# A change to a kernel

A Trainium2 kernel in Tile for eight cores. Each change is traced through the code before it is run; then its result is given, and at the end why.

## The inputs

From the reference program:

~~~python
kernel_name = 'mk_conv_preact_d1_conv_nchw256_e681e6'
_drawn_inputs = setup_float32
def setup_float32(seed: int = 0):
    np.random.seed(seed)
    _w = jnp.asarray
    def _rec_inputs():
        import jax
        import jax.numpy as jnp
        _gk = jax.random.key(0)
        x = 1.508e-05 + 1 * jax.random.normal(jax.random.fold_in(_gk, 1), (4, 256, 256, 256), jnp.float32)
        return x
    x = _rec_inputs()
    def _L0_conv_setup():
        import jax, jax.numpy as jnp
        import numpy as np
        N = 4
        C = 256
        H = 256
        W = 256
        P = 32
        W_GRAD = 0.5
        W_ACT = 0.5
        PROP = 0.5
        def _grad_mag(x):
            n, c, h, w = x.shape
            xf = x.reshape(n * c, 1, h, w)
            gx = jnp.array([[[[-1.0, 0.0, 1.0]]]], dtype=x.dtype)
            gy = jnp.array([[[[-1.0], [0.0], [1.0]]]], dtype=x.dtype)
            dn = ('NCHW', 'OIHW', 'NCHW')
            ex = jax.lax.conv_general_dilated(xf, gx, (1, 1), ((0, 0), (1, 1)), dimension_numbers=dn)
            ey = jax.lax.conv_general_dilated(xf, gy, (1, 1), ((1, 1), (0, 0)), dimension_numbers=dn)
            return (jnp.abs(ex) + jnp.abs(ey)).reshape(n, c, h, w)
        key = jax.random.key(0)
        x = jax.random.normal(key, (N, C, H, W), dtype=jnp.float32)
        return {'x': x}
    _L0_conv_all = _L0_conv_setup()
    _L0_conv_in = {k: v for k, v in _L0_conv_all.items() if k in ()}
    del _L0_conv_all
    return {
        "x": x,
    }
def setup_float32(seed=0):
    import zlib
    import numpy as np
    out = dict(_drawn_inputs(seed))
    spreads = {}
    factors = {}
    for name, (base, spread) in spreads.items():
        noise = np.random.default_rng([zlib.crc32(name.encode()), seed]).standard_normal(out[name].shape)
        drawn = base * np.exp(spread * noise) if base else spread * noise
        out[name] = jnp.asarray(drawn.astype(out[name].dtype))
    for name, factor in factors.items():
        out[name] = (out[name] * factor).astype(out[name].dtype)
    return out
def setup_inputs():
    return {k: jnp.asarray(v).astype(jnp.bfloat16) for k, v in setup_float32(0).items()}
~~~

## The kernel

This version passes the check below.

~~~python
from contextlib import ExitStack
import numpy as np
from concourse import mybir, bass
from concourse.libnrt import get_dma_mask_from_physical, PhysicalAddress, logical_to_physical_core_id
BF = mybir.dt.bfloat16
F32 = mybir.dt.float32
OP = mybir.AluOpType
AF = mybir.ActivationFunctionType
AX = mybir.AxisListType
ET = mybir.EngineType
N, C, H, W = 4, 256, 256, 256
NCORE = 8
SLOTS = 4
NRING = 3
NEL = 8 * H * W
TINY = -1e-37
def input_shard_spec():
    return {}
def _consts():
    p = np.arange(128)
    c, hs = p // 16, p % 16
    h2, c2, pr2 = p // 64, (p // 8) % 8, p % 8
    cols = {}
    m64 = np.arange(64)
    pair = ((c[:, None] == m64 // 8) & ((hs // 2)[:, None] == m64 % 8)).astype(np.float32)
    cols["pair"] = pair
    cols["pos"] = 0.5 * pair
    cols["neg"] = -0.5 * pair
    cols["sht"] = ((p[:, None] == p[None, :] - 1) & (hs[None, :] != 0)).astype(np.float32)
    cols["shb"] = ((p[:, None] == p[None, :] + 1) & (hs[None, :] != 15)).astype(np.float32)
    for h in range(2):
        cols[f"exp{h}"] = (
            (h2[:, None] == h) & (c2[:, None] == c[None, :]) & (pr2[:, None] == (hs // 2)[None, :])
        ).astype(np.float32)
    cols["idx"] = np.broadcast_to(np.arange(256, dtype=np.float32), (128, 256)).copy()
    nb = sum(v.shape[1] for v in cols.values())
    cols["edge"] = np.stack([hs == 0, hs == 15], 1).astype(np.float32)
    cols["dsel"] = ((h2 * 8 + c2)[:, None] == np.arange(16)[None, :]).astype(np.float32)
    cols["prsel"] = (pr2[:, None] == np.arange(8)[None, :]).astype(np.float32)
    cols["rep8"] = ((p[:, None] < 8) & (p[:, None] == pr2[None, :])).astype(np.float32)
    off, o = {}, 0
    for k, v in cols.items():
        off[k] = (o, o + v.shape[1])
        o += v.shape[1]
    arr = np.concatenate(list(cols.values()), 1).astype(np.float32)
    cab = np.zeros((8, 128, 2), np.float32)
    for r in range(8):
        for q in range(2):
            cab[r, :, q] = 32 * r + 16 * q + 8 * h2 + c2
    return arr, off, nb, cab
def kernel(tc, ins, outs):
    nc = tc.nc
    x, out = ins["x"], outs[0]
    groups = [list(range(8))]
    arr, off, nb, cab = _consts()
    cbt = nc.inline_tensor(arr[:, :nb].astype(mybir.dt.np(BF)), name="cbt")
    cft = nc.inline_tensor(np.ascontiguousarray(arr[:, nb:]), name="cft")
    cabt = nc.inline_tensor(cab, name="cabt")
    pid = nc.sync.partition_id()
    with ExitStack() as es:
        P = lambda name, bufs: es.enter_context(tc.sbuf_pool(name=name, bufs=bufs))
        PS = lambda name, bufs: es.enter_context(tc.psum_pool(name=name, bufs=bufs))
        cp = P("cp", 1)
        xp = P("xp", 8)
        mp = P("mp", 2)
        rp = P("rp", NRING)
        sp = P("sp", 2)
        kp = P("kp", 2)
        psA, psX, psM, psR = PS("psA", 2), PS("psX", 2), PS("psM", 2), PS("psR", 2)
        es.enter_context(tc.manual_schedule())
        def load(n, s):
            xt = xp.tile([128, 16, W], BF, name="xt")
            nc.sync.dma_start(
                out=xt[:].rearrange("p r w -> p (r w)"),
                in_=x[n, bass.ds(pid * 32 + 8 * s, 8)].rearrange("c (hs r) w -> (c hs) (r w)", r=16),
            )
            return xt
        xts = {0: [load(0, s) for s in range(2)]}
        cb = cp.tile([128, nb], BF, name="cb")
        nc.scalar.dma_start(out=cb[:], in_=cbt[:, :])
        cf = cp.tile([128, arr.shape[1] - nb], F32, name="cf")
        nc.scalar.dma_start(out=cf[:], in_=cft[:, :])
        cabs = cp.tile([128, 2], F32, name="cabs")
        nc.sync.dma_start(out=cabs[:], in_=cabt[bass.ds(pid, 1), :, :].rearrange("a p q -> (a p) q"))
        xts[0] += [load(0, s) for s in range(2, 4)]
        xts[1] = [load(1, s) for s in range(4)]
        B = lambda k: cb[:, off[k][0]:off[k][1]]
        Fc = lambda k: cf[:, off[k][0] - nb:off[k][1] - nb]
        inv = cp.tile([128, 128], F32, name="inv")
        nc.gpsimd.memset(inv[:], 1.0 / NEL)
        warm = cp.tile([128, 1], F32, name="warm")
        nc.scalar.activation(warm[:], inv[:, 0:1], AF.Sqrt)
        tie = cp.tile([128, 2, 256], BF, name="tie")
        for q in range(2):
            nc.vector.tensor_scalar(tie[:, q, :], B("idx"), cabs[:, q:q + 1], TINY, OP.is_lt, OP.mult)
        junk = cp.tile([128, 16 * W], BF, name="junk")
        sums = []
        for q in range(2):
            t = cp.tile([128, 4], F32, name=f"sums{q}")
            nc.gpsimd.memset(t[:], 0.0)
            sums.append(t)
        def mmseq(seq):
            for o, wk, r, st, sp_ in seq:
                nc.tensor.matmul(o, B(wk), r, start=st, stop=sp_, skip_group_check=True)
        def zipped(a, b):
            r = []
            for i in range(max(len(a), len(b))):
                r += a[i:i + 1] + b[i:i + 1]
            mmseq(r)
        def scores(n):
            st = {"sv": []}
            mine = kp.tile([8, 2, 128], F32, name="mine")
            pr = []
            for q in range(2):
                pr.append(dict(
                    acc=psA.tile([128, 2, W], F32, name="acc"), xs=psX.tile([128, 2, W], F32, name="xs"),
                    xsb=kp.tile([128, 2, W], F32, name="xsb"), sums=sums[q]))
            half = lambda s: (64 * (s % 2), 64 * (s % 2) + 64)
            def sq(s):
                nc.scalar.activation(junk[:], xts[n][s][:].rearrange("p r w -> p (r w)"), AF.Square,
                                     accum_out=pr[s // 2]["sums"][:, 2 + s % 2:3 + s % 2])
            def xc(s):
                lo, hi = half(s)
                d = pr[s // 2]
                nc.scalar.activation(d["xsb"][lo:hi], d["xs"][lo:hi], AF.Copy, accum_out=d["sums"][lo:hi, s % 2:s % 2 + 1])
            def xs_mm(s):
                lo, hi = half(s)
                return [(pr[s // 2]["xs"][lo:hi], "pair", xts[n][s][:, 2 * j:2 * j + 2, :], j == 0, j == 7) for j in range(8)]
            def mx(s):
                xt = xts[n][s]
                t = mp.tile([128, 16, W], BF, name="m")
                nc.vector.tensor_tensor(t[:, :, 0:254], xt[:, :, 0:254], xt[:, :, 2:256], OP.max)
                lo, hi = half(s)
                A = pr[s // 2]["acc"][lo:hi]
                return [(A[:, :, 1:255], "pair", t[:, 2 * j:2 * j + 2, 0:254], j == 0, False) for j in range(8)]
            def my(s):
                xt = xts[n][s]
                t = mp.tile([128, 16, W], BF, name="m")
                nc.vector.tensor_tensor(t[:, 1:15, :], xt[:, 0:14, :], xt[:, 2:16, :], OP.max)
                lo, hi = half(s)
                A = pr[s // 2]["acc"][lo:hi]
                return [(A, "pair", t[:, 1 + 2 * j:3 + 2 * j, :], False, False) for j in range(7)]
            def stats_mm(q):
                d = pr[q]
                stp = psM.tile([128, 512], F32, name="psm")
                nc.tensor.matmul(stp[:, 0:4], inv[:], d["sums"][:], start=True, stop=True)
                d["stp"] = stp
            def stats(q):
                d = pr[q]
                mv = kp.tile([128, 4], F32, name="mv")
                nc.vector.tensor_copy(mv[:], d["stp"][:, 0:4])
                em = kp.tile([128, 2, 2], F32, name="em")
                nc.vector.tensor_tensor(em[:], mv[:, 0:2].unsqueeze(2).broadcast_to([128, 2, 2]),
                                        Fc("edge").unsqueeze(1).broadcast_to([128, 2, 2]), OP.mult)
                nv = kp.tile([128, 2], F32, name="nv")
                nc.vector.tensor_tensor(nv[:], mv[:, 0:2], mv[:, 0:2], OP.mult)
                nc.vector.tensor_tensor(nv[:], mv[:, 2:4], nv[:], OP.subtract)
                nc.vector.tensor_scalar(nv[:], nv[:], 0.0, 1e-5, OP.max, OP.add)
                d["mv"], d["em"], d["nv"] = mv, em, nv
            def shift(s):
                shp = psM.tile([128, 512], F32, name="psm")
                xt = xts[n][s]
                nc.tensor.matmul(shp[:, 0:256], B("sht"), xt[:, 15, :], start=True, stop=True)
                nc.tensor.matmul(shp[:, 256:512], B("shb"), xt[:, 0, :], start=True, stop=True)
                return shp
            def halo(s, shp):
                d = pr[s // 2]
                hal = sp.tile([128, 2, W], BF, name="hal")
                for e in range(2):
                    nc.scalar.activation(hal[:, e, :], shp[:, 256 * e:256 * e + 256], AF.Identity,
                                         bias=d["em"][:, s % 2, e:e + 1])
                return hal
            def sqrt(q):
                d = pr[q]
                sd = kp.tile([128, 2], F32, name="sd")
                nc.scalar.activation(sd[:], d["nv"][:], AF.Sqrt)
                d["sd"] = sd
            def ed(s, hal):
                xt = xts[n][s]
                t = sp.tile([128, 2, W], BF, name="ed")
                nc.vector.tensor_tensor(t[:], hal[:], xt[:, 1:15:13, :], OP.max)
                lo, hi = half(s)
                A = pr[s // 2]["acc"][lo:hi]
                return [(A, "pair", t[:], False, False), (A, "pos", xt[:, 0:16:15, :], False, False),
                        (A, "neg", hal[:], False, False)]
            def mm(s):
                xt = xts[n][s]
                t = mp.tile([128, 16, W], BF, name="m")
                nc.vector.tensor_scalar(t[:], xt[:], pr[s // 2]["mv"][:, s % 2:s % 2 + 1], None, OP.max)
                lo, hi = half(s)
                A = pr[s // 2]["acc"][lo:hi]
                return ([(A, "pair", t[:, 2 * j:2 * j + 2, :], False, False) for j in range(8)]
                        + [(A[:, :, 0:256:255], "pair", t[:, 2 * j:2 * j + 2, 1:255:253], False, j == 7) for j in range(8)])
            def pretail(q):
                d = pr[q]
                mv = d["mv"]
                sv = kp.tile([128, 2, 3], F32, name=f"sv{q}")
                m16 = sp.tile([128, 2], BF, name="m16")
                nc.vector.tensor_copy(m16[:], mv[:, 0:2])
                nc.vector.tensor_copy(sv[:, :, 0], m16[:])
                nc.vector.reciprocal(sv[:, :, 1], d["sd"][:])
                nc.vector.scalar_tensor_tensor(sv[:, :, 2], mv[:, 0:2], -1.0, sv[:, :, 1], OP.mult, OP.mult)
                st["sv"].append(sv)
                mP = sp.tile([128, 2], F32, name="mP")
                for h in range(2):
                    nc.vector.tensor_copy(mP[64 * h:64 * h + 64, :], sv[64 * h:64 * h + 64, h, 0:2])
                xsb = d["xsb"]
                r2 = sp.tile([128, 8], F32, name="r2")
                nc.vector.tensor_reduce(r2[:], xsb[:].rearrange("p a (k w) -> p k a w", k=8), AX.XY, OP.add)
                f = sp.tile([128, 2, 9], F32, name="f")
                m16x = sp.tile([128, 3], F32, name="m16x")
                nc.vector.tensor_scalar(m16x[:, 0:1], mP[:, 0:1], 16.0, None, OP.mult)
                nc.vector.tensor_scalar(m16x[:, 1:2], mP[:, 0:1], 1024.0, None, OP.mult)
                nc.vector.tensor_scalar(m16x[:, 2:3], mP[:, 1:2], 2.0, None, OP.mult)
                nc.vector.tensor_tensor(f[:, :, 1:8], xsb[:, :, 31:224:32], xsb[:, :, 32:225:32], OP.subtract)
                nc.vector.tensor_scalar(f[:, :, 0:1], xsb[:, :, 0:1], -1.0, m16x[:, 0:1], OP.mult, OP.add)
                nc.vector.tensor_scalar(f[:, :, 8:9], xsb[:, :, 255:256], m16x[:, 0:1], None, OP.subtract)
                dd = sp.tile([128, 9], F32, name="d")
                nc.vector.tensor_tensor(dd[:], f[:, 0, :], f[:, 1, :], OP.add)
                hb = sp.tile([128, 8], F32, name="hb")
                nc.vector.tensor_tensor(hb[:], dd[:, 0:8], dd[:, 1:9], OP.subtract)
                t1 = sp.tile([128, 8], F32, name="t1")
                nc.vector.scalar_tensor_tensor(t1[:], r2[:], -5.0, hb[:], OP.mult, OP.subtract)
                nc.vector.tensor_scalar(t1[:], t1[:], m16x[:, 1:2], mP[:, 1:2], OP.subtract, OP.mult)
                d["t1"], d["m16x"] = t1, m16x
            def tail(q):
                d = pr[q]
                r1 = sp.tile([128, 8], F32, name="r1")
                nc.vector.tensor_reduce(r1[:], d["acc"][:].rearrange("p a (k w) -> p k a w", k=8), AX.XY, OP.add)
                S = kp.tile([128, 8], F32, name=f"S{q}")
                nc.vector.scalar_tensor_tensor(S[:], r1[:], d["m16x"][:, 2:3], d["t1"][:], OP.mult, OP.add)
                st[f"S{q}"] = S
                rd = sp.tile([128, 16, 8], F32, name="rd")
                nc.vector.tensor_tensor(
                    rd[:], S[:].unsqueeze(1).broadcast_to([128, 16, 8]),
                    Fc("dsel").unsqueeze(2).broadcast_to([128, 16, 8]), OP.mult)
                gp = psM.tile([128, 512], F32, name="psm")
                nc.tensor.matmul(gp[0:8, 0:128], Fc("prsel"), rd[:].rearrange("p a b -> p (a b)"), start=True, stop=True)
                nc.scalar.copy(mine[:, q, :], gp[0:8, 0:128])
            sq(0)
            mmseq(xs_mm(0))
            xc(0)
            g_x0 = mx(0)
            g_y0 = my(0)
            sq(1)
            zipped(g_x0, xs_mm(1))
            mmseq(g_y0)
            xc(1)
            g_x1 = mx(1)
            g_y1 = my(1)
            sq(2)
            zipped(g_x1, xs_mm(2))
            xc(2)
            stats_mm(0)
            mmseq(g_y1)
            stats(0)
            sh0, sh1 = shift(0), shift(1)
            hal0, hal1 = halo(0, sh0), halo(1, sh1)
            sqrt(0)
            sq(3)
            g_x2 = mx(2)
            g_y2 = my(2)
            zipped(g_x2, xs_mm(3))
            xc(3)
            stats_mm(1)
            g_e0 = ed(0, hal0)
            g_m0 = mm(0)
            mmseq(g_y2)
            mmseq(g_e0 + g_m0)
            g_e1 = ed(1, hal1)
            g_m1 = mm(1)
            mmseq(g_e1)
            stats(1)
            sh2, sh3 = shift(2), shift(3)
            hal2, hal3 = halo(2, sh2), halo(3, sh3)
            sqrt(1)
            g_x3 = mx(3)
            mmseq(g_m1)
            g_y3 = my(3)
            mmseq(g_x3)
            g_e2 = ed(2, hal2)
            g_m2 = mm(2)
            mmseq(g_y3)
            mmseq(g_e2)
            g_e3 = ed(3, hal3)
            g_m3 = mm(3)
            zipped(g_e3 + g_m3, g_m2)
            pretail(0)
            pretail(1)
            tail(0)
            tail(1)
            st["mine"] = mine
            return st
        def exchange(st):
            every = cp.tile([8, NCORE, 256], F32, name=f"every")
            with tc.collective(replica_groups=groups, shared_outs=[every[:]], sems=1) as cc:
                (rs,) = cc.sems
                inc = cc.remote_dma_broadcast_einops(
                    every[:], st["mine"][:].rearrange("p a b -> p (a b)"), remote_sem=rs, repeat="R p f -> S p R f")
                cc.wait_inc(rs, inc, acquire=[every[:]])
            st["every"] = every
        def apply(n, st):
            ev = st["every"][:].rearrange("p r (c k) -> p k (r c)", k=8)
            cnt = kp.tile([128, 2, 8], F32, name="cnt")
            jr = sp.tile([128, 256], BF, name="jr")
            for k2 in range(4):
                R = psR.tile([128, 2, 256], F32, name="R")
                nc.tensor.matmul(R[:], Fc("rep8")[0:8, :], ev[:, 2 * k2:2 * k2 + 2, :], start=True, stop=True)
                for kk in range(2):
                    k = 2 * k2 + kk
                    for q in range(2):
                        nc.vector.scalar_tensor_tensor(
                            jr[:], R[:, kk, :], st[f"S{q}"][:, k:k + 1], tie[:, q, :],
                            OP.subtract, OP.is_gt, accum_out=cnt[:, q, k:k + 1])
            mk = kp.tile([128, 2, 8], BF, name="mk")
            nc.vector.tensor_scalar(mk[:], cnt[:], 127.5, None, OP.is_lt)
            for s in range(SLOTS):
                q, h = s // 2, s % 2
                sv = st["sv"][q]
                ep = psM.tile([128, 512], F32, name="psm")
                nc.tensor.matmul(ep[:, 0:8], B(f"exp{h}"), mk[:, q, :], start=True, stop=True)
                ab = sp.tile([128, 2, 8], F32, name="ab")
                nc.vector.tensor_scalar(ab[:, 0, :], ep[:, 0:8], sv[:, h, 1:2], 1.0, OP.mult, OP.add)
                nc.vector.tensor_scalar(ab[:, 1, :], ep[:, 0:8], sv[:, h, 2:3], None, OP.mult)
                xt = xts[n][s]
                for k in range(8):
                    v = xt[:, :, 32 * k:32 * k + 32]
                    nc.vector.tensor_scalar(v, v, ab[:, 0, k:k + 1], ab[:, 1, k:k + 1], OP.mult, OP.add)
        def own_store(n, s):
            nc.sync.dma_start(
                out=out[n, 8 * s:8 * s + 8].rearrange("c (hs r) w -> (c hs) (r w)", r=16),
                in_=xts[n][s][:].rearrange("p r w -> p (r w)"), cond=(pid == 0))
        def round_(n, s, hf):
            recv = rp.tile([128, 7, 8 * W], BF, name="recv")
            src = xts[n][s]
            k = 8 * n + 2 * s + hf
            with tc.collective(replica_groups=groups, shared_outs=[recv[:]], sems=1,
                               alternate_barrier_sems=True, stream=f"ring{k % NRING}") as cc:
                (rs,) = cc.sems
                for arm in tc.SwitchCoreId([ET.Pool], n=128):
                    r = arm.logical % 8
                    base = arm.logical - r
                    if r == 0:
                        cc.wait_entry_barrier(synchronizes=[])
                        tot = sum(
                            bin(get_dma_mask_from_physical(logical_to_physical_core_id(base + t), int(arm))).count("1")
                            for t in range(1, 8))
                        cc.wait_inc(rs, tot, acquire=[recv[:]])
                    else:
                        tp = logical_to_physical_core_id(base)
                        pa = PhysicalAddress.from_phys(tp)
                        cc.remote_dma(
                            recv[:, r - 1, :], src[:, 8 * hf:8 * hf + 8, :].rearrange("p r w -> p (r w)"),
                            remote_sem=rs, pid=pa.pnc, routing_id=pa.rid,
                            dma_engine_mask=get_dma_mask_from_physical(int(arm), tp))
            ov = out[n].rearrange("(r s c) (hs f rr) w -> r s f (c hs) (rr w)", r=8, s=4, hs=16, f=2)
            nc.sync.dma_start(
                out=ov[1:8, s, hf].rearrange("r p e -> p r e"), in_=recv[:], cond=(pid == 0))
        sts = {0: scores(0)}
        exchange(sts[0])
        apply(0, sts[0])
        for n in range(N):
            if n + 1 < N:
                sts[n + 1] = scores(n + 1) if n == 0 else sts[n + 1]
            nxt = []
            for s in range(SLOTS):
                own_store(n, s)
                round_(n, s, 0)
                round_(n, s, 1)
                if n + 2 < N:
                    nxt.append(load(n + 2, s))
                if s == 1 and n + 1 < N:
                    exchange(sts[n + 1])
                    apply(n + 1, sts[n + 1])
            if n + 2 < N:
                xts[n + 2] = nxt
                sts[n + 2] = scores(n + 2)
~~~

## The check

Each version is built for the chip and then run in the instruction-level simulator with its race detector on. The run must end, and the outputs must be finite and agree with the reference within bounds. A version can fail by a data race, a semaphore race, a deadlock, NaN or inf, wrong values, a read of memory that it has not written, or a refusal by the build. The simulator fills memory that was never written with NaN and refuses most reads of bytes that still belong to an earlier tile. Tile gives a tile its slot at its first write; tiles of one tag take their slots in the order in which the code first writes them, while other ready work may be reordered; a deadlock over slots is found when the kernel is built. The race detector takes semaphore waits and drains, with what follows from them, as order. Queue order serves between TensorE's matmuls and transposes, except in the row-tile case below; on another engine it does not order a compute instruction's write after an earlier compute instruction's read, whatever the distance. It also counts as data races, when nothing orders them, two engines on one PSUM bank and 32-partition quadrant, reads included; two matmuls from different row tiles of one tiling mode into one bank and quadrant; and two Pool instructions in which different Q7 cores both read or both write the same 16 partitions, the cores being counted from each operand's start partition. A wait on an engine's compute instruction covers its earlier compute instructions. Most reads of SBUF or PSUM bytes last written under another tensor's name are refused, padding included.

## Change 1, to the kernel above

~~~diff
--- before.py
+++ after.py
@@ -12,6 +12,7 @@
 NCORE = 8
 SLOTS = 4
 NRING = 3
+NWARM = 12
 NEL = 8 * H * W
 TINY = -1e-37
 def input_shard_spec():
@@ -28,6 +29,7 @@
     cols["neg"] = -0.5 * pair
     cols["sht"] = ((p[:, None] == p[None, :] - 1) & (hs[None, :] != 0)).astype(np.float32)
     cols["shb"] = ((p[:, None] == p[None, :] + 1) & (hs[None, :] != 15)).astype(np.float32)
+    nb1 = sum(v.shape[1] for v in cols.values())
     for h in range(2):
         cols[f"exp{h}"] = (
             (h2[:, None] == h) & (c2[:, None] == c[None, :]) & (pr2[:, None] == (hs // 2)[None, :])
@@ -38,6 +40,10 @@
     cols["dsel"] = ((h2 * 8 + c2)[:, None] == np.arange(16)[None, :]).astype(np.float32)
     cols["prsel"] = (pr2[:, None] == np.arange(8)[None, :]).astype(np.float32)
     cols["rep8"] = ((p[:, None] < 8) & (p[:, None] == pr2[None, :])).astype(np.float32)
+    eye = np.eye(128, dtype=np.float32)
+    cols["i25"], cols["ihp"], cols["ihn"] = -2.5 * eye, 0.5 * eye, -0.5 * eye
+    k8 = np.arange(8)
+    cols["cvec"] = np.broadcast_to(1024.0 + 32.0 * ((k8 == 0) | (k8 == 7)), (128, 8)).astype(np.float32)
     off, o = {}, 0
     for k, v in cols.items():
         off[k] = (o, o + v.shape[1])
@@ -47,13 +53,15 @@
     for r in range(8):
         for q in range(2):
             cab[r, :, q] = 32 * r + 16 * q + 8 * h2 + c2
-    return arr, off, nb, cab
+    return arr, off, nb1, nb, cab
 def kernel(tc, ins, outs):
     nc = tc.nc
     x, out = ins["x"], outs[0]
     groups = [list(range(8))]
-    arr, off, nb, cab = _consts()
-    cbt = nc.inline_tensor(arr[:, :nb].astype(mybir.dt.np(BF)), name="cbt")
+    arr, off, nb1, nb, cab = _consts()
+    bfa = arr[:, :nb].astype(mybir.dt.np(BF))
+    cbt = nc.inline_tensor(np.ascontiguousarray(bfa[:, :nb1]), name="cbt")
+    cbt2 = nc.inline_tensor(np.ascontiguousarray(bfa[:, nb1:]), name="cbt2")
     cft = nc.inline_tensor(np.ascontiguousarray(arr[:, nb:]), name="cft")
     cabt = nc.inline_tensor(cab, name="cabt")
     pid = nc.sync.partition_id()
@@ -64,6 +72,7 @@
         xp = P("xp", 8)
         mp = P("mp", 2)
         rp = P("rp", NRING)
+        gp_ = P("gp", 1)
         sp = P("sp", 2)
         kp = P("kp", 2)
         psA, psX, psM, psR = PS("psA", 2), PS("psX", 2), PS("psM", 2), PS("psR", 2)
@@ -73,26 +82,32 @@
             nc.sync.dma_start(
                 out=xt[:].rearrange("p r w -> p (r w)"),
                 in_=x[n, bass.ds(pid * 32 + 8 * s, 8)].rearrange("c (hs r) w -> (c hs) (r w)", r=16),
+                cond=None if n < 2 else (pid != 0),
             )
             return xt
-        xts = {0: [load(0, s) for s in range(2)]}
-        cb = cp.tile([128, nb], BF, name="cb")
-        nc.scalar.dma_start(out=cb[:], in_=cbt[:, :])
-        cf = cp.tile([128, arr.shape[1] - nb], F32, name="cf")
-        nc.scalar.dma_start(out=cf[:], in_=cft[:, :])
-        cabs = cp.tile([128, 2], F32, name="cabs")
-        nc.sync.dma_start(out=cabs[:], in_=cabt[bass.ds(pid, 1), :, :].rearrange("a p q -> (a p) q"))
-        xts[0] += [load(0, s) for s in range(2, 4)]
-        xts[1] = [load(1, s) for s in range(4)]
-        B = lambda k: cb[:, off[k][0]:off[k][1]]
-        Fc = lambda k: cf[:, off[k][0] - nb:off[k][1] - nb]
+        wz = cp.tile([128, 512], BF, name="wz")
+        nc.gpsimd.memset(wz[:], 1.0)
         inv = cp.tile([128, 128], F32, name="inv")
         nc.gpsimd.memset(inv[:], 1.0 / NEL)
         warm = cp.tile([128, 1], F32, name="warm")
         nc.scalar.activation(warm[:], inv[:, 0:1], AF.Sqrt)
+        cb = cp.tile([128, nb1], BF, name="cb")
+        nc.scalar.dma_start(out=cb[:], in_=cbt[:, :])
+        xts = {0: [load(0, s) for s in range(4)]}
+        cf = cp.tile([128, arr.shape[1] - nb], F32, name="cf")
+        nc.sync.dma_start(out=cf[:], in_=cft[:, :])
+        xts[1] = [load(1, s) for s in range(2)]
+        cb2 = cp.tile([128, nb - nb1], BF, name="cb2")
+        nc.sync.dma_start(out=cb2[:], in_=cbt2[:, :])
+        cabs = cp.tile([128, 2], F32, name="cabs")
+        nc.sync.dma_start(out=cabs[:], in_=cabt[bass.ds(pid, 1), :, :].rearrange("a p q -> (a p) q"))
+        xts[1] += [load(1, s) for s in range(2, 4)]
+        B = lambda k: cb[:, off[k][0]:off[k][1]] if off[k][1] <= nb1 else cb2[:, off[k][0] - nb1:off[k][1] - nb1]
+        Fc = lambda k: cf[:, off[k][0] - nb:off[k][1] - nb]
+        wps = psR.tile([128, 2, 256], F32, name="R")
+        for i in range(NWARM):
+            nc.tensor.matmul(wps[0:64], wz[:, 0:64], wz[:], start=True, stop=True)
         tie = cp.tile([128, 2, 256], BF, name="tie")
-        for q in range(2):
-            nc.vector.tensor_scalar(tie[:, q, :], B("idx"), cabs[:, q:q + 1], TINY, OP.is_lt, OP.mult)
         junk = cp.tile([128, 16 * W], BF, name="junk")
         sums = []
         for q in range(2):
@@ -191,44 +206,39 @@
                 A = pr[s // 2]["acc"][lo:hi]
                 return ([(A, "pair", t[:, 2 * j:2 * j + 2, :], False, False) for j in range(8)]
                         + [(A[:, :, 0:256:255], "pair", t[:, 2 * j:2 * j + 2, 1:255:253], False, j == 7) for j in range(8)])
+            def patch_sums(q):
+                A, xsb = pr[q]["acc"], pr[q]["xsb"]
+                blk = lambda t: t[:].rearrange("p a (k w) -> p a k w", k=8)
+                for o, wk, r in (
+                    (A[:], "i25", xsb[:]),
+                    (blk(A)[:, :, :, 0:32:31], "ihp", blk(xsb)[:, :, :, 0:32:31]),
+                    (A[:, :, 32:225:32], "ihn", xsb[:, :, 31:224:32]),
+                    (A[:, :, 31:224:32], "ihn", xsb[:, :, 32:225:32]),
+                ):
+                    nc.tensor.matmul(o, Fc(wk), r, start=False, stop=False, skip_group_check=True)
             def pretail(q):
                 d = pr[q]
                 mv = d["mv"]
-                sv = kp.tile([128, 2, 3], F32, name=f"sv{q}")
+                sv = kp.tile([128, 2, 4], F32, name=f"sv{q}")
                 m16 = sp.tile([128, 2], BF, name="m16")
                 nc.vector.tensor_copy(m16[:], mv[:, 0:2])
-                nc.vector.tensor_copy(sv[:, :, 0], m16[:])
-                nc.vector.reciprocal(sv[:, :, 1], d["sd"][:])
-                nc.vector.scalar_tensor_tensor(sv[:, :, 2], mv[:, 0:2], -1.0, sv[:, :, 1], OP.mult, OP.mult)
+                nc.vector.reciprocal(sv[:, :, 0], d["sd"][:])
+                nc.vector.scalar_tensor_tensor(sv[:, :, 1], mv[:, 0:2], -1.0, sv[:, :, 0], OP.mult, OP.mult)
+                nc.vector.scalar_tensor_tensor(sv[:, :, 2], m16[:], -1.0, sv[:, :, 0], OP.mult, OP.mult)
+                nc.vector.tensor_scalar(sv[:, :, 3], sv[:, :, 0], 2.0, None, OP.mult)
                 st["sv"].append(sv)
-                mP = sp.tile([128, 2], F32, name="mP")
+                mP = kp.tile([128, 2], F32, name="mP")
                 for h in range(2):
-                    nc.vector.tensor_copy(mP[64 * h:64 * h + 64, :], sv[64 * h:64 * h + 64, h, 0:2])
-                xsb = d["xsb"]
-                r2 = sp.tile([128, 8], F32, name="r2")
-                nc.vector.tensor_reduce(r2[:], xsb[:].rearrange("p a (k w) -> p k a w", k=8), AX.XY, OP.add)
-                f = sp.tile([128, 2, 9], F32, name="f")
-                m16x = sp.tile([128, 3], F32, name="m16x")
-                nc.vector.tensor_scalar(m16x[:, 0:1], mP[:, 0:1], 16.0, None, OP.mult)
-                nc.vector.tensor_scalar(m16x[:, 1:2], mP[:, 0:1], 1024.0, None, OP.mult)
-                nc.vector.tensor_scalar(m16x[:, 2:3], mP[:, 1:2], 2.0, None, OP.mult)
-                nc.vector.tensor_tensor(f[:, :, 1:8], xsb[:, :, 31:224:32], xsb[:, :, 32:225:32], OP.subtract)
-                nc.vector.tensor_scalar(f[:, :, 0:1], xsb[:, :, 0:1], -1.0, m16x[:, 0:1], OP.mult, OP.add)
-                nc.vector.tensor_scalar(f[:, :, 8:9], xsb[:, :, 255:256], m16x[:, 0:1], None, OP.subtract)
-                dd = sp.tile([128, 9], F32, name="d")
-                nc.vector.tensor_tensor(dd[:], f[:, 0, :], f[:, 1, :], OP.add)
-                hb = sp.tile([128, 8], F32, name="hb")
-                nc.vector.tensor_tensor(hb[:], dd[:, 0:8], dd[:, 1:9], OP.subtract)
-                t1 = sp.tile([128, 8], F32, name="t1")
-                nc.vector.scalar_tensor_tensor(t1[:], r2[:], -5.0, hb[:], OP.mult, OP.subtract)
-                nc.vector.tensor_scalar(t1[:], t1[:], m16x[:, 1:2], mP[:, 1:2], OP.subtract, OP.mult)
-                d["t1"], d["m16x"] = t1, m16x
+                    nc.vector.tensor_copy(mP[64 * h:64 * h + 64, :], sv[64 * h:64 * h + 64, h, 2:4])
+                t1 = kp.tile([128, 8], F32, name="t1")
+                nc.vector.tensor_scalar(t1[:], Fc("cvec"), mP[:, 0:1], None, OP.mult)
+                d["t1"], d["mP"] = t1, mP
             def tail(q):
                 d = pr[q]
                 r1 = sp.tile([128, 8], F32, name="r1")
                 nc.vector.tensor_reduce(r1[:], d["acc"][:].rearrange("p a (k w) -> p k a w", k=8), AX.XY, OP.add)
                 S = kp.tile([128, 8], F32, name=f"S{q}")
-                nc.vector.scalar_tensor_tensor(S[:], r1[:], d["m16x"][:, 2:3], d["t1"][:], OP.mult, OP.add)
+                nc.vector.scalar_tensor_tensor(S[:], r1[:], d["mP"][:, 1:2], d["t1"][:], OP.mult, OP.add)
                 st[f"S{q}"] = S
                 rd = sp.tile([128, 16, 8], F32, name="rd")
                 nc.vector.tensor_tensor(
@@ -240,52 +250,50 @@
             sq(0)
             mmseq(xs_mm(0))
             xc(0)
-            g_x0 = mx(0)
-            g_y0 = my(0)
+            mmseq(mx(0))
+            g = my(0)
             sq(1)
-            zipped(g_x0, xs_mm(1))
-            mmseq(g_y0)
+            zipped(xs_mm(1), g)
             xc(1)
-            g_x1 = mx(1)
-            g_y1 = my(1)
-            sq(2)
-            zipped(g_x1, xs_mm(2))
-            xc(2)
             stats_mm(0)
-            mmseq(g_y1)
+            g = mx(1)
+            sq_early = n > 0
+            if sq_early:
+                sq(2)
+            zipped(xs_mm(2), g)
+            mmseq(my(1))
             stats(0)
             sh0, sh1 = shift(0), shift(1)
             hal0, hal1 = halo(0, sh0), halo(1, sh1)
             sqrt(0)
+            if not sq_early:
+                sq(2)
+            xc(2)
             sq(3)
-            g_x2 = mx(2)
-            g_y2 = my(2)
-            zipped(g_x2, xs_mm(3))
+            zipped(xs_mm(3), mx(2))
             xc(3)
+            mmseq(my(2))
+            patch_sums(0)
+            g = ed(0, hal0)
+            mmseq(g + mm(0))
+            g = ed(1, hal1)
+            mmseq(g + mm(1))
+            pretail(0)
+            mmseq(mx(3))
             stats_mm(1)
-            g_e0 = ed(0, hal0)
-            g_m0 = mm(0)
-            mmseq(g_y2)
-            mmseq(g_e0 + g_m0)
-            g_e1 = ed(1, hal1)
-            g_m1 = mm(1)
-            mmseq(g_e1)
+            mmseq(my(3))
             stats(1)
             sh2, sh3 = shift(2), shift(3)
             hal2, hal3 = halo(2, sh2), halo(3, sh3)
             sqrt(1)
-            g_x3 = mx(3)
-            mmseq(g_m1)
-            g_y3 = my(3)
-            mmseq(g_x3)
-            g_e2 = ed(2, hal2)
-            g_m2 = mm(2)
-            mmseq(g_y3)
-            mmseq(g_e2)
-            g_e3 = ed(3, hal3)
-            g_m3 = mm(3)
-            zipped(g_e3 + g_m3, g_m2)
-            pretail(0)
+            patch_sums(1)
+            if n == 0:
+                for q in range(2):
+                    nc.vector.tensor_scalar(tie[:, q, :], B("idx"), cabs[:, q:q + 1], TINY, OP.is_lt, OP.mult)
+            g = ed(2, hal2)
+            mmseq(g + mm(2))
+            g = ed(3, hal3)
+            mmseq(g + mm(3))
             pretail(1)
             tail(0)
             tail(1)
@@ -303,29 +311,45 @@
             ev = st["every"][:].rearrange("p r (c k) -> p k (r c)", k=8)
             cnt = kp.tile([128, 2, 8], F32, name="cnt")
             jr = sp.tile([128, 256], BF, name="jr")
+            mk = kp.tile([128, 2, 8], BF, name="mk")
+            Rs = mp.tile([128, 8, 256], F32, name="m")
+            def rank(q, k, src):
+                nc.vector.scalar_tensor_tensor(jr[:], src, st[f"S{q}"][:, k:k + 1], tie[:, q, :],
+                                               OP.subtract, OP.is_gt, accum_out=cnt[:, q, k:k + 1])
+            def coef(q):
+                sv = st["sv"][q]
+                nc.vector.tensor_scalar(mk[:, q, :], cnt[:, q, :], 127.5, None, OP.is_lt)
+                ep = psM.tile([128, 512], F32, name="psm")
+                ab = kp.tile([128, 2, 2, 8], F32, name=f"ab{q}")
+                for h in range(2):
+                    nc.tensor.matmul(ep[:, 8 * h:8 * h + 8], B(f"exp{h}"), mk[:, q, :], start=True, stop=True)
+                for h in range(2):
+                    e = ep[:, 8 * h:8 * h + 8]
+                    nc.vector.tensor_scalar(ab[:, h, 0, :], e, sv[:, h, 0:1], 1.0, OP.mult, OP.add)
+                    nc.vector.tensor_scalar(ab[:, h, 1, :], e, sv[:, h, 1:2], None, OP.mult)
+                return ab
+            def affine(s, ab, act):
+                xt, h = xts[n][s], s % 2
+                for k in range(8):
+                    v = xt[:, :, 32 * k:32 * k + 32]
+                    if act:
+                        nc.scalar.activation(v, v, AF.Identity, scale=ab[:, h, 0, k:k + 1], bias=ab[:, h, 1, k:k + 1])
+                    else:
+                        nc.vector.tensor_scalar(v, v, ab[:, h, 0, k:k + 1], ab[:, h, 1, k:k + 1], OP.mult, OP.add)
             for k2 in range(4):
                 R = psR.tile([128, 2, 256], F32, name="R")
                 nc.tensor.matmul(R[:], Fc("rep8")[0:8, :], ev[:, 2 * k2:2 * k2 + 2, :], start=True, stop=True)
+                nc.scalar.copy(Rs[:, 2 * k2:2 * k2 + 2, :], R[:])
                 for kk in range(2):
-                    k = 2 * k2 + kk
-                    for q in range(2):
-                        nc.vector.scalar_tensor_tensor(
-                            jr[:], R[:, kk, :], st[f"S{q}"][:, k:k + 1], tie[:, q, :],
-                            OP.subtract, OP.is_gt, accum_out=cnt[:, q, k:k + 1])
-            mk = kp.tile([128, 2, 8], BF, name="mk")
-            nc.vector.tensor_scalar(mk[:], cnt[:], 127.5, None, OP.is_lt)
-            for s in range(SLOTS):
-                q, h = s // 2, s % 2
-                sv = st["sv"][q]
-                ep = psM.tile([128, 512], F32, name="psm")
-                nc.tensor.matmul(ep[:, 0:8], B(f"exp{h}"), mk[:, q, :], start=True, stop=True)
-                ab = sp.tile([128, 2, 8], F32, name="ab")
-                nc.vector.tensor_scalar(ab[:, 0, :], ep[:, 0:8], sv[:, h, 1:2], 1.0, OP.mult, OP.add)
-                nc.vector.tensor_scalar(ab[:, 1, :], ep[:, 0:8], sv[:, h, 2:3], None, OP.mult)
-                xt = xts[n][s]
-                for k in range(8):
-                    v = xt[:, :, 32 * k:32 * k + 32]
-                    nc.vector.tensor_scalar(v, v, ab[:, 0, k:k + 1], ab[:, 1, k:k + 1], OP.mult, OP.add)
+                    rank(0, 2 * k2 + kk, R[:, kk, :])
+            ab = coef(0)
+            affine(0, ab, False)
+            affine(1, ab, True)
+            for k in range(8):
+                rank(1, k, Rs[:, k, :])
+            ab = coef(1)
+            affine(2, ab, False)
+            affine(3, ab, False)
         def own_store(n, s):
             nc.sync.dma_start(
                 out=out[n, 8 * s:8 * s + 8].rearrange("c (hs r) w -> (c hs) (r w)", r=16),
@@ -334,9 +358,9 @@
             recv = rp.tile([128, 7, 8 * W], BF, name="recv")
             src = xts[n][s]
             k = 8 * n + 2 * s + hf
-            with tc.collective(replica_groups=groups, shared_outs=[recv[:]], sems=1,
+            with tc.collective(replica_groups=groups, shared_outs=[recv[:]], sems=2,
                                alternate_barrier_sems=True, stream=f"ring{k % NRING}") as cc:
-                (rs,) = cc.sems
+                rs, ls = cc.sems
                 for arm in tc.SwitchCoreId([ET.Pool], n=128):
                     r = arm.logical % 8
                     base = arm.logical - r
@@ -349,29 +373,64 @@
                     else:
                         tp = logical_to_physical_core_id(base)
                         pa = PhysicalAddress.from_phys(tp)
+                        mask = get_dma_mask_from_physical(int(arm), tp)
+                        piece = src[:, 8 * hf:8 * hf + 8, :]
                         cc.remote_dma(
-                            recv[:, r - 1, :], src[:, 8 * hf:8 * hf + 8, :].rearrange("p r w -> p (r w)"),
-                            remote_sem=rs, pid=pa.pnc, routing_id=pa.rid,
-                            dma_engine_mask=get_dma_mask_from_physical(int(arm), tp))
+                            recv[:, r - 1, :], piece.rearrange("p r w -> p (r w)"),
+                            remote_sem=rs, local_sem=ls, pid=pa.pnc, routing_id=pa.rid, dma_engine_mask=mask)
+                        cc.wait_inc(ls, bin(mask).count("1"), acquire_for_writing=[piece],
+                                    block_collective=k >= 8 * N - 4)
             ov = out[n].rearrange("(r s c) (hs f rr) w -> r s f (c hs) (rr w)", r=8, s=4, hs=16, f=2)
             nc.sync.dma_start(
                 out=ov[1:8, s, hf].rearrange("r p e -> p r e"), in_=recv[:], cond=(pid == 0))
+        def stage(n, s):
+            stg = gp_.tile([128, 16 * W], BF, name="stg")
+            nc.sync.dma_start(out=stg[:], in_=x[n, 8 * s:8 * s + 8].rearrange("c (hs r) w -> (c hs) (r w)", r=16),
+                              cond=(pid == 1 + s % 3))
+            return stg
+        def feed(n, s, stg):
+            xt = xts[n][s]
+            with tc.collective(replica_groups=groups, shared_outs=[xt[:]], sems=1,
+                               alternate_barrier_sems=True, stream="feed") as cc:
+                (rs,) = cc.sems
+                for arm in tc.SwitchCoreId([ET.Pool], n=128):
+                    r = arm.logical % 8
+                    base = arm.logical - r
+                    f = 1 + s % 3
+                    if r == f:
+                        tp = logical_to_physical_core_id(base)
+                        pa = PhysicalAddress.from_phys(tp)
+                        cc.remote_dma(xt[:].rearrange("p r w -> p (r w)"), stg[:], remote_sem=rs,
+                                      pid=pa.pnc, routing_id=pa.rid,
+                                      dma_engine_mask=get_dma_mask_from_physical(int(arm), tp))
+                    else:
+                        cc.wait_entry_barrier(synchronizes=[])
+                        if r == 0:
+                            mask = get_dma_mask_from_physical(logical_to_physical_core_id(base + f), int(arm))
+                            cc.wait_inc(rs, bin(mask).count("1"), acquire=[xt[:]])
         sts = {0: scores(0)}
         exchange(sts[0])
         apply(0, sts[0])
+        sts[1] = scores(1)
+        due = None
+        for s in range(SLOTS):
+            own_store(0, s)
         for n in range(N):
-            if n + 1 < N:
-                sts[n + 1] = scores(n + 1) if n == 0 else sts[n + 1]
-            nxt = []
             for s in range(SLOTS):
-                own_store(n, s)
+                if n:
+                    own_store(n, s)
                 round_(n, s, 0)
                 round_(n, s, 1)
+                nxt = None
                 if n + 2 < N:
-                    nxt.append(load(n + 2, s))
-                if s == 1 and n + 1 < N:
+                    xts.setdefault(n + 2, []).append(load(n + 2, s))
+                if due:
+                    feed(*due)
+                    if due[1] == SLOTS - 1:
+                        sts[due[0]] = scores(due[0])
+                    due = None
+                if n + 2 < N:
+                    due = (n + 2, s, stage(n + 2, s))
+                if s == 2 and n + 1 < N:
                     exchange(sts[n + 1])
                     apply(n + 1, sts[n + 1])
-            if n + 2 < N:
-                xts[n + 2] = nxt
-                sts[n + 2] = scores(n + 2)
~~~

### Trace

**Step 1. The diff in order.**
- `_consts` gains `nb1`, three 128-column fp32 identities and `cvec`. The bf16 constants split into `cbt` (448 columns) and `cbt2` (512).
- Pool `gp_` has one slot. `load` gains `cond=None if n < 2 else (pid != 0)`. The constant loads are reordered, and `wz` and `wps` (tag `R`) are new.
- `patch_sums` adds fp32 matmuls into `acc`. `sv` becomes four wide, and `mP`, `t1` move to `kp`.
- `scores` is reordered, and `tie` is written inside it when `n == 0`.
- `apply` gains `Rs` (tag `m`), `rank`, `coef`, and `affine` partly on ScalarE.
- `round_` gets `sems=2`, with `ls` as `local_sem`. `stage` and `feed` are new, and the main loop is rebuilt.

**Step 2. Does patch_sums equal the removed formula?** The old `hb_k` is xs[32k-1] - xs[32k] - xs[32k+31] + xs[32k+32], and the old bias was `-5*r2 - hb`. With the later factor 2·rstd, -2.5 gives -5. `ihp` on `0:32:31` gives plus both edges. `ihn` from `31:224:32` into `32:225:32` gives minus the left neighbour for k=1..7; the other `ihn` gives minus the right neighbour for k=0..6.
For k=0 the old `f[:, :, 0]` added 16m on each of two rows, so 32m entered with a minus sign; k=7 is alike. `cvec` holds 1056 there and 1024 elsewhere, and `mP[:, 0:1]` is -m16·rstd. The sums agree.

**Step 3. Are the accumulation bits right?** For q=0, `mx(0)` and `mx(1)` start their 64-partition halves, and `patch_sums(0)` follows both `my`. Columns 0 and 255 have clear bits until `my` writes them whole, as the Trainium skill's PSUM page says for a matmul without `first_mm`. For q=1, `mx(2)`, `my(2)`, `mx(3)` and `my(3)` all precede `patch_sums(1)`. No later start reaches either bank. Each output is at most 512 fp32, and `blk(...)` has three free dims.

**Step 4. Does any constant or tile get read before its writer?** `exp0` starts at column 448 = `nb1`, so `B` selects `cb2` at offset 0; `idx` ends at 960, or 512 in `cb2`. `tie` is written in `scores(0)`, ahead of `apply(0)`. `mv` and `em` for q=0 precede `halo(0)`, and `mv` and `sd` precede `pretail(0)`. `stats_mm(1)` follows `sq(2)`, `xc(2)`, `sq(3)` and `xc(3)`.
`wps` is written over 64 partitions and never read; later `R` tiles are written whole.

**Step 5. Slots of `m` and `psm`.** Every `m` tile's matmuls are written before two further tiles of that tag appear, and `Rs` comes after all four `mm`. `psm` takes `stp`, `sh0`, `sh1`, with `stats(0)` reading the first before the third is written. In `coef`, the second start clears bits of the bank and leaves the first eight columns' data. ScalarE and VectorE both read `R` in one bank; Tile puts same-bank accesses of two engines in order.

**Step 6. Space.** Bytes per partition:
- xp 65536, mp 16384, rp 86016, stg 8192, junk 8192, every 8192: 192512.
- Other cp: cb 896, cf 2184, cabs 8, wz 1024, inv 512, warm 4, cb2 1024, tie 1024, sums 32: 6708.
- sp: (1024+1024+4+32+512+512)·2 = 6216.
- kp: mine 1024, xsb 2048, mv 16, em 16, nv 8, sd 8, sv 64, mP 8, t1 32, S 64, cnt 64, mk 32, ab 256: 3640·2 = 7280.

The raw total is 212716. The Trainium skill's SBUF page gives 224 KiB less 16 KiB, about 208 KiB or 212992, so 276 bytes remain. Rounding each slot to 32 bytes gives 213088, which is 96 over; rounding each tag's total gives 212896, which fits. The printed lines do not settle the rounding, nor does "≈208" fix the limit to the byte. This stays open as the main build risk.

**Step 7. Who fills core 0's later tiles?** For n=2, `load(2, s)` is skipped on core 0. `stage(2, 0)` fills `stg` on core 1 at trip (0,0), and `feed(2, 0)` runs at (0,1). `feed(2, 3)` runs at (1,0), just before `scores(2)`; `exchange(sts[2])` is at (1,2). `feed(3, 3)` runs at (2,0), before `exchange(sts[3])` at (2,2). Core 0 waits `rs` for the engine-mask count and acquires `xt`. The slot's earlier reader, `own_store(0, s)`, precedes the feed in code, and `xt` is a `shared_outs` of a collective with an entry barrier. Every reader therefore has its bytes.

**Step 8. Can `stg` be overwritten while a remote DMA reads it?** The staging core is 1, 2, 3, 1 for s=0..3. `stage(3, 0)` on core 1 comes right after `feed(2, 3)`, which read core 1's `stg` without `local_sem`. If only issue were tracked, this would race. `exchange` also reads `mine` without a local semaphore. How a collective tracks its source is not printed, so this remains a possibility and no proven fault.

**Step 9. `ls` in round_.** Each sender's DMA raises `ls` by the mask's bit count, and the wait asks that same count with `acquire_for_writing=[piece]`. For k=0..15 `load(n+2, s)` rewrites the piece on senders, so the wait protects it. For k=16..27 no writer follows, and only k≥28 sets `block_collective`. The effect of that flag is unseen.

**Step 10. Circular waits.** All cores meet the collectives in the same order. At (1,0) `feed(2, 3)` needs a stage issued at (0,3) and a slot freed by `round_(0, 3)`, both earlier. Nothing found waits on later work.

**Step 11. Legality of the new forms.** ScalarE `affine` takes [128,1] fp32 scale and bias from `ab`, as an ACTIVATE allows. The warm matmul writes 64×2×256 from a 512-column moving operand: equal counts in different shapes, with the shape test unseen.

**Step 12. Weighing.** The arithmetic, slots and collective order trace through. The riskiest new access is core 0's read of a fed `xt`, closed by `cc.wait_inc(rs, bin(mask).count("1"), acquire=[xt[:]])`. Space is met first if it fails at all, then `stg`. The forecast is a pass, with a narrow margin on space.

Verdict before the run: it passes the check (chance of passing: 60 in 100).

### Result

The version was refused by the build.

~~~text
ValueError: Not enough space for pool "kp" with 7.3125 kb per partition, max_allocated=0 in MemoryType.SB. There was 7.0625 kb per partition left
Pool allocated at kernel.py:69
~~~

## Trying a fix

Step 6 left this space question open. Its `kp` tags, each slot rounded to 32 bytes, total 3744 bytes. Times two slots this is 7488, the message's 7.3125 kb. Only 7.0625 kb, or 7232 bytes, is left, so 256 are missing. Moving the never-read `jr` from two-slot `sp` to one-slot `cp` frees 512.

~~~diff
--- before.py
+++ after.py
@@ -311,5 +311,5 @@
             ev = st["every"][:].rearrange("p r (c k) -> p k (r c)", k=8)
             cnt = kp.tile([128, 2, 8], F32, name="cnt")
-            jr = sp.tile([128, 256], BF, name="jr")
+            jr = cp.tile([128, 256], BF, name="jr")
             mk = kp.tile([128, 2, 8], BF, name="mk")
             Rs = mp.tile([128, 8, 256], F32, name="m")
~~~

`sp` shrinks by 1024 bytes and `cp` grows by 512, so 7744 bytes should stand before `kp`, which needs 7488; 256 remain. Only VectorE writes `jr`, and nothing reads it, so one slot adds at most a wait of VectorE on its own earlier work. The risk left is what the refusal hid: the reuse of `stg` after a feed without a local semaphore, the waits on `ls`, and the first run of the numbers. Chance of passing: 72 in 100.

The patched version passed the check.

The run confirms that moving `jr` makes `kp` fit, and that the reuse of `stg`, the waits on `ls` and the outputs pass the check; the patched version was not run on a chip. The patch cures the shortage and keeps all of the change. It gives up only the second slot of `jr`, which VectorE alone writes. Giving `ab0` and `ab1` one tag would free 256 bytes more.

## Why change 1 failed

Tile pads each SBUF slot to 32 bytes per partition, before the slots of a pool are added up. Every pool open at once must fit into what the DMA-descriptor scratch leaves, about 208 KiB per partition by the Trainium skill's SBUF page.

Before the change there was no `stg` (8192 bytes), no `wz` (1024) and no three fp32 identities (1536), and that room kept `kp` inside the limit.

On a chip. The build refuses this version, so no program exists and nothing reaches a chip.

The trace in hindsight. Step 6 had the right sum and left it unused: "rounding each slot to 32 bytes gives 213088, which is 96 over". It then set against this a per-tag rounding of 212896 and closed with "The printed lines do not settle the rounding". The padding applies to each slot, so only 213088 was the candidate, and it exceeded the step's own 212992.

The printed tiles ahead of `kp` take 205600, which with the 7232 left implies a limit of 212832. Even 212896 exceeds that. The 160 bytes between 212832 and 212992 are not explained by the printed tiles. The patched version's total is 212576, which is 256 below the implied limit.

Step 12 demoted the result to "a narrow margin on space" and forecast a pass, although an excess was on the page.

Step 9 left `block_collective` unseen. With it the count runs as a Pool wait; without it later writes of `piece` still wait for it. Step 8's doubt about `stg` was no failure here: the patched version keeps `stage` and `feed` unchanged and passes.

To carry over. When a change adds tiles to an SBUF that is nearly full, pad every slot to 32 bytes before multiplying by `bufs`, and treat a sum above the roughly 208 KiB limit as a refusal.
